# A change to a kernel

A Trainium2 kernel in raw Bass. Each change is traced through the code before it is run; then its result is given, and at the end why.

## The inputs

From the reference program:

~~~python
kernel_name = 'mk_gnn_preln_d2_gnn_r8_99d4df'
~~~

The reference program's inputs, by name, type and shape:

~~~text
x: float32 [6250, 256]
src: int32 [206250]
dst: int32 [206250]
edge_type_8: int32 [206250]
L0_gnn_weight: float32 [8, 256, 256]
L0_gnn_bias: float32 [256]
L1_gnn_W: float32 [256, 256]
L1_gnn_b: float32 [256]
~~~

## The kernel

This version passes the check below. Parts that the changes do not touch are left out, as marked.

~~~python
import concourse.bass as bass
from concourse import mybir
from contextlib import ExitStack
P = 128
LOT = 3
WIN = 16
LOTS = 11
LEADIN = 3
SUB = 8
SPAN = 4
PAIR = 2
PAD_DST = 30000.0
# ... lines 13 to 23 left out
RING0 = 7
HOTS = 5
AHEAD = 4
LOT_BANKS = 2
LOTS_PER_BANK = 2
NHOT = 8
WRAP = 3
COUNT_BANK = 2
NCOUNT = 3
IOTA_BANK = 5
LEAD = 3
# ... lines 35 to 41 left out
DIRECT = 4
LATE_TILE = 30
WIDE = 8
# ... lines 45 to 50 stand in the diff
        self.nb = d // P
        self.cps = LOT * LOTS
        self.chunks = -(-e // P)
        self.segs = -(-self.chunks // self.cps)
        self.tiles = -(-n // P)
        self.kt = -(-(self.segs + 1) * LOTS // P)
        self.ncol = self.kt * P * LOT
        self.cols = self.segs * self.cps + LOT
        self.nw = P // SUB
        self.nsub = self.tiles * self.nw
        self.sets = -(-self.nsub // P)
# ... lines 62 to 64 left out
        assert ends[-1] == self.tiles
        self.batch = [(e - m, e) for e, m in zip(ends, BATCHES)]
        ends = [sum(GROUPS[:g + 1]) for g in range(self.groups)]
        assert ends[-1] == self.tiles == self.segs and max(GROUPS) == GROUP
        self.group = [(e - m, e) for e, m in zip(ends, GROUPS)]
        self.last_rows = n - P * (self.tiles - 1)
    def group_of(self, t):
        return next(g for g, (a, end) in enumerate(self.group) if a <= t < end)
def seg_start(s):
    return LEADIN + LOTS * s if s else 0
def seg_of(n):
    return max((n - LEADIN) // LOTS, 0)
def ahead(value):
    return not isinstance(value, int) or value > 0
def program(nc, x, src, dst, etype, w0, b0, w1, b1, out):
    f32, bf16, i32, i16 = mybir.dt.float32, mybir.dt.bfloat16, mybir.dt.int32, mybir.dt.int16
    ALU, ACT, AX = mybir.AluOpType, mybir.ActivationFunctionType, mybir.AxisListType
    D = Dims(x.shape[0], src.shape[0], x.shape[1], w0.shape[0])
    N, E, DF, R, NB, KT, T = D.n, D.e, D.d, D.rel, D.nb, D.kt, D.tiles
    DF3 = 3 * DF
    LIM = 2 * P - WIN
# ... lines 86 to 93 left out
    with whole:
        def sb(name, shape, dt, ctx=whole):
            return ctx.enter_context(nc.sbuf_tensor(name, shape, dt))
        def sem(name, ctx=whole):
            return ctx.enter_context(nc.semaphore(name))
        ident = sb("ident", [P, P], f32)
        identb = sb("identb", [P, P], bf16)
        ones = sb("ones", [P, P], bf16)
        iota = sb("iota", [P, R * WIN], bf16)
        iota4 = sb("iota4", [P, P, SPAN], bf16)
        LE = LOT * P
        eps = sb("eps", [P, 1], f32)
        bias0 = sb("bias0", [1, DF], f32)
        w0t = sb("w0t", [P, R, NB, DF], f32)
# ... lines 108 to 113 left out
        ps_slot = whole.enter_context(nc.psum_tensor("ps_slot", [P, 6, 512], f32))
        ps_proj = whole.enter_context(nc.psum_tensor("ps_proj", [P, 512], f32))
        ps_aux = whole.enter_context(nc.psum_tensor("ps_aux", [P, 512], f32))
        with ExitStack() as pro:
# ... lines 118 to 160 left out
            def _(eng):
# ... lines 162 to 169 left out
                def put_ends():
# ... lines 171 to 173 left out
                    for i in range(2):
                        eng.dma_start(ends_d[i, 0:D.ncol].rearrange("(k p q) -> p k q", p=P, q=LOT),
                                      ends[:, i, :].rearrange("p (k q) -> p k q", q=LOT)).then_inc(S["endw"], 16)
# ... lines 177 to 183 left out
                def get_starts():
                    eng.wait_ge(S["offw"], 16)
                    row = offs_d.rearrange("(o k) p -> o (k p)", o=1)[:, 0:D.segs * LOTS].rearrange("o (s j) -> o s j", j=LOTS)
                    eng.dma_start(offr[:, :, 0:LOTS], row).then_inc(S["offrd"], 16)
# ... lines 188 to 203 left out
            def _(eng):
# ... lines 205 to 223 left out
                def root(li):
                    a, b = XL[li]
                    eng.wait_ge(S["agg"], li + 1)
                    eng.activation(rs[:, a:b], mv[:, a:b, 1], ACT.Sqrt, bias=eps[:, :]).then_inc(S["sd"], 1)
# ... lines 228 to 235 left out
                def cast_edges():
                    eng.wait_ge(S["ld_e"], 16 * 3 * n_edma)
                    eng.activation(ef[3][:, :, :], er[0][:, :, :], ACT.Copy).then_inc(S["cast"], 1)
                    eng.activation(ef[0][:, :, :], er[1][:, :, :], ACT.Copy).then_inc(S["cast"], 1)
                def sum_unsorted():
                    eng.wait_ge(S["unsorted"], 1)
                    eng.activation(unsorted[:, :, :], unsorted[:, :, :], ACT.Relu, accum_out=nbad[:, 2:3]).then_inc(S["unsorted"], 1)
                def copy_keys(i):
# ... lines 244 to 247 left out
                    eng.activation(dest[:, k * LE:k * LE + m * LOT].rearrange("p (l q) -> p q l", q=LOT),
                                   ps_slot[:, i % 6, 0:LE].rearrange("p (q l) -> p q l", q=LOT)[:, :, 0:m], ACT.Copy).then_inc(S["acp"], 1)
# ... lines 250 to 264 left out
            def _(eng):
# ... lines 266 to 270 left out
                eng.iota(chunk_id[:, :], [[P, KT]], base=0, channel_multiplier=1).then_inc(S["const"], 1)
                eng.memset(ident[:, :], 0.0).then_inc(S["cnst0"], 1)
# ... lines 273 to 293 left out
                eng.tensor_tensor(unsorted[:, :, 0:LE - 1], ef[3][:, :, 0:LE - 1], ef[3][:, :, 1:LE], ALU.subtract).then_inc(S["unsorted"], 1)
            @block.vector
            def _(eng):
                seg_f, base, rel, orig = (small[:, i, :] for i in range(4))
# ... lines 298 to 321 left out
                def edge_keys():
                    bc = small[:, 1, :].unsqueeze(2).to_broadcast([P, KT, LE])
                    step(eng.tensor_tensor(ef[2][:, :, :], ef[3][:, :, :], bc, ALU.subtract))
                    eng.scalar_tensor_tensor(ef[1][:, :, :], er[2][:, :, :], float(WIN), ef[2][:, :, :], ALU.mult, ALU.add).then_inc(S["edge"], 1)
# ... lines 326 to 351 left out
                def check_part(n):
# ... lines 353 to 369 left out
                    elif n == 6:
                        eng.tensor_tensor(cnt_in[:, :], nbad[:, 0:1], nbad[:, 4:5], ALU.subtract).then_inc(S["inw"], 1)
# ... lines 372 to 397 left out
            def _(eng):
# ... lines 399 to 401 left out
                for a in (0, 1):
                    for k in range(KT):
                        if ahead(n - 5):
                            eng.wait_ge(S["acp"], n - 5)
                        if n == KT:
                            eng.wait_ge(S["edge"], 1)
                            eng.transpose(ps_proj[0:KT, 0:P], small[:, 2, :], ident[:, :]).then_inc(S["rtp"], 1)
# ... lines 409 to 427 left out
def finishing(nc, D, layer, V, ctx, path):
# ... lines 429 to 431 left out
    R = D.rel if first else 1
    NB, DF, DF3, T = D.nb, D.d, 3 * D.d, D.tiles
    xres, ps_proj, dinv = V.get("xres"), V["ps_proj"], V["dinv"]
    def sb(name, shape, dt):
        return ctx.enter_context(nc.sbuf_tensor(f"{name}_{path}{layer}", shape, dt))
    def sem(name):
        return ctx.enter_context(nc.semaphore(f"{path}{layer}_{name}"))
# ... lines 439 to 457 left out
    def tile_io(eng, t, n=None):
# ... lines 459 to 479 left out
    def finish_act(eng, t):
# ... lines 481 to 485 left out
        eng.activation(h32[:, :], x1[:, :], ACT.Relu, scale=ab[:, 0:1], bias=ab[:, 1:2]).then_inc(E["h32"], 1)
# ... lines 487 to 489 left out
        eng.activation(hs[:, 0:DF], h32[:, :], ACT.Copy).then_inc(E["hi"], 1)
        eng.wait_ge(E["r1"], t + 1)
        eng.activation(hs[:, DF:2 * DF], r1[:, :], ACT.Copy).then_inc(E["mid"], 1)
    def finish_dve(eng, t, n=None):
        n = t if n is None else n
        if first:
# ... lines 496 to 516 left out
            eng.tensor_tensor(r1[:, :], h32[:, :], hs[:, 0:DF], ALU.subtract).then_inc(E["r1"], 1)
            eng.wait_ge(E["r1"], t + 1)
            eng.wait_ge(E["mid"], t + 1)
            eng.tensor_tensor(hs[:, 2 * DF:DF3], r1[:, :], hs[:, DF:2 * DF], ALU.subtract).then_inc(E["lo"], 1)
        else:
            scale(eng, t, n)
            leaky(eng, n)
            residual(eng, n)
    def scale(eng, t, n):
# ... lines 526 to 537 left out
    def project(eng, t, part, act_share=True):
# ... lines 539 to 544 left out
        if first:
            if part == 0:
                eng.matmul(ps_proj[:, 0:DF], V["onef"][:, :], V["bias0"][:, :], start=True, stop=False)
            for r in range(part * R // 2, (part + 1) * R // 2):
                for b in range(NB):
                    last = eng.matmul(ps_proj[:, 0:DF], tile_in[:, b, r, :], V["w0t"][:, r, b, :], start=False,
                                      stop=(r == R - 1 and b == NB - 1))
# ... lines 552 to 556 left out
    return dict(tile_in=tile_in, hs=hs, E=E, s_proj=s_proj, s_x1=s_x1, s_cpv=s_cpv, s_cpa=s_cpa, s_mark=s_mark,
                tile_io=tile_io, finish_act=finish_act, finish_dve=finish_dve, scale=scale, leaky=leaky, residual=residual, project=project)
class Plan:
# ... lines 560 to 581 stand in the diff
        counted = [FIRST_WIN + (end * D.nw - 1) * last_window // D.nsub + LEAD + 9 for _, end in D.group]
        self.look, self.fetch, self.count_at, self.key_at, self.turn_at = {}, {}, {}, {}, {}
        self.degree_out, self.degree_in = {}, {}
        for b in range(D.sets):
            due = FIRST_WIN + b * P * last_window // D.nsub
# ... lines 587 to 594 left out
            self.turn_at[due - 14 if b else FIRST_SET + 10] = b
        self.turn_win = {}
        for n, b in self.turn_at.items():
# ... lines 598 to 603 stand in the diff
        started = set()
        self.moved = None
        pe, n, half = 0.0, 0, 0
# ... lines 607 to 613 stand in the diff
            while (half or todo) and pe + 1.2 <= limit and len(self.pieces.get(n, ())) < (2 if n < self.counts_end else 4):
                if n < self.counts_end and (n in self.pieces or n - 1 in self.pieces):
                    break
                if not half:
                    u = self.choose(D, n, todo, counted, stored)
# ... lines 619 to 639 left out
        self.group_done = {g: max(i for i, u in enumerate(self.units) if u[0] == g) for g in range(D.groups)}
        ready = sorted((max(self.last_slot[self.group_done[g]] + 1, self.tail + 2), t)
                       for g, (a, end) in enumerate(D.group) for t in range(a, end))
        order = [u for n in sorted(self.pieces) for u in self.pieces[n]]
        early = sum(len(self.pieces[n]) for n in self.pieces if n < self.counts_end)
        self.bank = [0 if i < early else (i - early) % 4 for i in range(len(order))]
        self.before = [max([j for j in range(i) if self.bank[j] == self.bank[i]], default=None) for i in range(len(order))]
        self.fin, slot, here = {}, self.tail, 0
        self.order = [t for _, t in ready]
        for k, (r, t) in enumerate(ready):
            if r > slot:
                slot, here = r, 0
            elif here == 4:
# ... lines 653 to 658 left out
    def place_widening(self, D):
        self.wide = [(u, t) for u, x in enumerate(self.units) for t in range(BATCHES[x[1]])]
        self.wide_first, self.used_first = [], []
        for u, x in enumerate(self.units):
# ... lines 663 to 667 left out
        for i, (u, t) in enumerate(self.wide):
            free = self.last_slot[self.wide[i - WIDE][0]] if i >= WIDE else 0
            n = self.first_slot[u] - WIDEN_AHEAD - 1
            sooner = 1 if n < self.counts_end or self.nlot <= n <= self.nlot + 2 else 0
            slot = max(slot, free, self.first_slot[u] - WIDEN_AHEAD - sooner)
            if slot < self.counts_end and len(self.widen.get(slot, ())) == WIDEN_MOST:
                slot += 1
            self.widen.setdefault(slot, []).append(i)
    def place_counts(self):
        self.count_buf, self.count_before, self.count_turn = [], [], []
        last = {}
        turns = [0] * 5
        for u in range(len(self.units)):
            n = self.first_slot[u]
            allowed = 2 if n < self.counts_end + 4 else 3 if n < self.nlot + 5 else 5
            buf = min(range(allowed), key=lambda i: last.get(i, -1))
            self.count_buf.append(buf)
            self.count_before.append(last.get(buf))
# ... lines 686 to 688 left out
    def choose(self, D, n, todo, counted, stored):
# ... lines 690 to 695 left out
        ready = [u for u in todo if n >= max(counted[u[0]], stored[u[1]]) and fits(*u)]
# ... lines 697 to 699 left out
        return min(ready, key=lambda u: (u[1] != now, u[1], u[0]))
def both_layers(nc, D, V):
# ... lines 702 to 704 left out
    R, NB, DF, DF3, T, SEGS = D.rel, D.nb, D.d, 3 * D.d, D.tiles, D.segs
    DF2 = 2 * DF
    NQ = NB * R
    W = R * WIN
    LIM = 2 * P - WIN
# ... lines 710 to 714 left out
    PL = Plan(D)
    idxT, iota, iota4, ident, identb, dinv, ps_slot, ps_proj, ps_aux = (
        V[k] for k in ("idxT", "iota", "iota4", "ident", "identb", "dinv", "ps_slot", "ps_proj", "ps_aux"))
    table1, x1_d = V["table1"], V["x1_d"]
    sums_d = nc.dram_tensor("sums_d", (P, NB, D.group[EARLY_GROUPS][0] * P), f32).ap()
# ... lines 720 to 722 left out
    dense_bank = (ps_aux[:, :], ps_slot[:, COUNT_BANK + 3, :], ps_slot[:, COUNT_BANK + 2, :], ps_slot[:, COUNT_BANK + 1, :])
    close_bank = (ps_slot[:, 0, 0:DF], ps_slot[:, 1, 0:DF], ps_slot[:, 2, 0:DF], ps_proj[:, 0:DF])
    NCLOSE = len(close_bank)
    with ExitStack() as ctx:
        def sb(name, shape, dt):
            return ctx.enter_context(nc.sbuf_tensor(f"{name}_f", shape, dt))
# ... lines 729 to 736 stand in the diff
        hs = sb("hs", [P, 2, DF2], f32)
        st6 = sb("st6", [P, 6], f32)
        mv = sb("mv", [P, 2], f32)
# ... lines 740 to 769 left out
        sums_e = sb("sums_e", [P, NB, EC], f32)
# ... lines 771 to 773 left out
        w_half = R // 2 * NB * DF
        w_raw = [home.rearrange("p (r b d) -> p r b d", r=R // 2, b=NB)
# ... lines 776 to 781 left out
        sums_l = staged[:, :].bitcast(f32)[:, 0:NB * LC].rearrange("p (b c) -> p b c", b=NB)
        sums_h = hots[:, 0:2 * NB * HC].bitcast(f32).rearrange("p (b c) -> p b c", b=NB)
# ... lines 784 to 791 left out
        numbers = ps_slot[:, IOTA_BANK, :].bitcast(bf16)
        lo_numbers = numbers[:, 0:SPAN * P].rearrange("p (l s) -> p l s", s=SPAN)
        m_numbers = numbers[:, SPAN * P:SPAN * P + MW]
        turned_numbers = ps_slot[:, COUNT_BANK, :].bitcast(bf16)
        number_rows = hots[:, 0:(SPAN + 1) * P]
        bias_all = iota4[:, :, :].rearrange("p l s -> p (l s)").bitcast(f32)
        s_iota = sem("iota")
# ... lines 799 to 806 left out
        s_wc = sem("weights_copied")
        s_bias = sem("bias_loaded")
# ... lines 809 to 814 stand in the diff
        s_pe = sem("lot_summed")
        s_acc = sem("lot_added")
# ... lines 817 to 826 left out
        s_hot = sem("hot")
        s_cnt = sem("counted")
        s_ev = sem("evacuated")
# ... lines 830 to 842 left out
        s_st = [sem(f"stored{i}") for i in range(2)]
# ... lines 844 to 852 left out
        def chunks_of(n):
            return min(LOT, D.chunks - LOT * n)
        def clears(s):
            return (s - 1) % WRAP > 0 and seg_start(s) + CLEAR_AT < PL.nlot
        def ring_ops(s):
            return sum((1 if r % WRAP == 0 else 0) * 2 + (1 if clears(r) else 0) for r in range(1, s))
        def ring_before(s):
            if s == 0:
                return 0
            return ring_ops(s) + (1 if s % WRAP == 0 else 0)
        def block_of(t):
            return (t % WRAP) * P
        FILLS = -(-LOTS // LOTS_PER_BANK)
        FILLS0 = -(-seg_start(1) // LOTS_PER_BANK)
        def fill_of(n):
            s = seg_of(n)
            return (FILLS0 + (s - 1) * FILLS if s else 0) + (n - seg_start(s)) // LOTS_PER_BANK
# ... lines 870 to 878 stand in the diff
        def parts_of(t):
            return 1 if t in (0, T - 1) else 2
# ... lines 881 to 896 left out
        def count_bank(w):
            return ps_slot[:, COUNT_BANK + w % NCOUNT, :]
        def turned(b):
# ... lines 900 to 914 left out
        last_rows = rows[:, 0:BATCHES[-1] * DF2].rearrange("p (t d) -> p t d", d=DF2)
# ... lines 916 to 930 left out
        STAGE_C = {PL.chain_at(t)[2]: t for t in range(T)}
# ... lines 932 to 934 left out
        def _(eng):
            eng.iota(iota_m[:, :], [[int(FAR), PAIR], [1, T]], base=0, channel_multiplier=0,
# ... lines 937 to 948 left out
            for n in range(PL.nlot):
# ... lines 950 to 954 left out
                if n >= RING0:
                    eng.wait_ge(s_pe, n - RING0 + 1)
                for c in range(chunks_of(n)):
                    eng.indirect_dma_start(rows0[:, k, c, :], None, V["table0"],
                                           bass.IndirectOffsetOnAxis(ap=idxT[:, n * LOT + c:n * LOT + c + 1], axis=0)).then_inc(s_rows[k], 16)
# ... lines 960 to 969 left out
        def _(eng):
# ... lines 971 to 996 left out
            def load_counts(u):
# ... lines 998 to 1001 left out
                elif PL.count_buf[u] == 2:
                    eng.wait_ge(s_cnt, D.nsub)
# ... lines 1004 to 1013 left out
            def move_back():
# ... lines 1015 to 1018 left out
                eng.wait_ge(s_cnt, D.nsub)
# ... lines 1020 to 1054 left out
            loaded_u, loaded_k, stored = 0, 0, 0
            for n in range(PL.slots + 4):
# ... lines 1057 to 1064 left out
                if n - 1 in STAGE_C:
                    store(STAGE_C[n - 1])
                    stored = STAGE_C[n - 1] + 1
# ... lines 1068 to 1088 left out
        def _(eng):
            def wrap(s):
                eng.wait_ge(s_acc, seg_start(s))
                eng.activation(acc[:, :, 0:P], acc[:, :, WRAP * P:(WRAP + 1) * P], ACT.Copy).then_inc(s_ring, 1)
            def clear(a, done):
                eng.activation(acc[:, :, a:a + P], ident[:, :].unsqueeze(1).to_broadcast([P, NQ, P]), ACT.Copy, scale=0.0).then_inc(done, 1)
# ... lines 1095 to 1097 left out
            def evacuate(w):
# ... lines 1099 to 1103 left out
                eng.activation(staging[:, h % 2, :, (w % HSUB) * SUB:(w % HSUB + 1) * SUB],
                               count_bank(w)[:, 0:SPAN * MW].rearrange("p (d t) -> p t d", t=T), ACT.Copy).then_inc(s_ev, 1)
            def copy_keys(b):
                if b >= 2:
                    eng.wait_ge(s_hot, P * (b - 1))
                eng.wait_ge(s_tp, b + 1)
                keys, lows = (turned(b)[:, i * SPAN * P:(i + 1) * SPAN * P].rearrange("p (s w) -> p s w", s=SPAN) for i in range(2))
                eng.activation(key_e[:, b % 2, :, :, :].rearrange("p w s q -> p s w q"),
                               keys.unsqueeze(3).to_broadcast([P, SPAN, P, 2]), ACT.Copy).then_inc(s_ke, 1)
                eng.activation(lo_e[:, b % 2, :, :].rearrange("p w s -> p s w"), lows, ACT.Copy).then_inc(s_ke, 1)
# ... lines 1114 to 1116 left out
            def store_others(h):
                a, b = own_columns(h)
                flat = staging[:, h % 2, :, :].rearrange("p t w -> p (t w)")
                eng.wait_ge(s_ev, (h + 1) * HSUB)
# ... lines 1121 to 1131 left out
            def stage_b(t):
# ... lines 1133 to 1135 left out
                eng.activation(hs[:, t % 2, DF:DF2], x_home(t), ACT.Relu, scale=ab[:, 0:1], bias=ab[:, 1:2]).then_inc(E["h32"], 1)
                eng.wait_ge(E["h32"], t + 1)
                if D.batch[-1][0] <= t < T - 1:
                    eng.wait_ge(s_pe, (PL.nlot - 1) // RING0 * RING0 + 1)
                eng.activation(parts_home(t)[:, 0:DF].bitcast(f32r), hs[:, t % 2, DF:DF2], ACT.Copy).then_inc(E["hi"], 1)
            def widen(i):
# ... lines 1142 to 1150 left out
                eng.activation(wide_of(i, u).rearrange("p (h c) -> p h c", c=HW), counts, ACT.Copy).then_inc(s_wide, 1)
            def build_gap(n):
                if n >= 2:
                    eng.wait_ge(s_oh, n - 1)
                for c in range(LOT):
                    last = eng.activation(gap[:, n % 2, c, :], iota[:, :], ACT.Abs, scale=-1.0, bias=V["key"][:, n * LOT + c:n * LOT + c + 1])
                last.then_inc(s_gap, 1)
            def build_onehot(n):
# ... lines 1159 to 1165 stand in the diff
            def copy_numbers():
                eng.wait_ge(s_nt, 1)
                eng.activation(number_rows[:, 0:SPAN * P], turned_numbers[:, 0:SPAN * P], ACT.Copy).then_inc(s_nr, 1)
                eng.activation(number_rows[0:MW, SPAN * P:(SPAN + 1) * P], turned_numbers[0:MW, SPAN * P:(SPAN + 1) * P], ACT.Copy).then_inc(s_nr, 1)
            build_gap(0)
            for n in range(AHEAD):
                build_gap(n + 1)
                build_onehot(n)
                if n == 0:
# ... lines 1175 to 1182 stand in the diff
                    copy_keys(PL.turn_at[n - 1])
                for w in PL.win.get(n - LEAD - 2, ()):
                    if w % HSUB == HSUB - 1:
                        store_own(w // HSUB)
                for w in PL.win.get(n - LEAD, ()):
                    evacuate(w)
# ... lines 1189 to 1197 stand in the diff
                        clear_tile(s - 1)
                if 2 <= n < R + 2:
                    copy_weights(n - 2)
# ... lines 1201 to 1204 left out
                for w in PL.win.get(n - LEAD, ()):
                    if w % HSUB == HSUB - 1:
                        store_others(w // HSUB)
                for i in PL.widen.get(n, ()):
                    widen(i)
        @block.vector
        def _(eng):
            def values(a, most, why):
                return nc.values_load_multi_w_load_instructions(
                    a, engines=(mybir.EngineType.DVE,), min_val=0, max_val=most, skip_runtime_bounds_check_because=why)[1]
            def starts(s):
# ... lines 1216 to 1222 stand in the diff
                    eng.wait_ge(s_zero, 2)
                if n == seg_start(1):
                    eng.wait_ge(s_zero, WRAP + 1)
                if s > 0 and n == seg_start(s):
                    eng.wait_ge(s_ring, ring_before(s))
                a = block_of(s)
# ... lines 1229 to 1234 stand in the diff
                eng.wait_ge(s_xt[t % 2], 16 * (t // 2 + 1))
                eng.tensor_tensor(x_home(t), x_home(t), bias_all, ALU.add).then_inc(E["xb"], 1)
            def stage_a(t):
# ... lines 1238 to 1257 left out
            def stage_c(t):
                eng.wait_ge(E["hi"], t + 1)
                eng.tensor_tensor(parts_home(t)[:, DF:DF2].bitcast(f32r), hs[:, t % 2, DF:DF2], parts_home(t)[:, 0:DF], ALU.subtract).then_inc(E["lo"], 1)
            def first_record(b):
                m = min(P, D.nsub - b * P)
# ... lines 1263 to 1269 left out
            def offsets(b, step):
# ... lines 1271 to 1285 left out
                if step == len(PARTS) - 1:
# ... lines 1287 to 1291 left out
                    eng.tensor_tensor(degrees[:, b % 2, :], n_less[:, 1:SUB + 1], n_less[:, 0:SUB], ALU.subtract).then_inc(s_deg, 1)
# ... lines 1293 to 1305 left out
            def build_hot(w):
                b, k = divmod(w, P)
# ... lines 1308 to 1312 left out
                eng.tensor_tensor(hot_m[:, w % NHOT, :, :].rearrange("p s (m q) -> p s m q", q=2),
                                  m_numbers.rearrange("p (m q) -> p m q", q=2).unsqueeze(1).to_broadcast([P, SPAN, MW // 2, 2]),
                                  key_e[:, b % 2, k, :, :].unsqueeze(2).to_broadcast([P, SPAN, MW // 2, 2]), ALU.is_equal)
                eng.tensor_tensor(hot_lo[:, w % NHOT, :, :], lo_numbers,
                                  lo_e[:, b % 2, k, :].unsqueeze(1).to_broadcast([P, P, SPAN]), ALU.is_equal).then_inc(s_hot, 1)
            def add_own(h):
                eng.wait_ge(s_ev, (h + 1) * HSUB)
# ... lines 1320 to 1323 left out
            def add_dense(u, half):
# ... lines 1325 to 1331 left out
                if first and g >= 2 * EARLY_GROUPS:
                    eng.wait_ge(s_cnt, D.nsub)
# ... lines 1334 to 1364 left out
            first_record(0)
            eng.wait_ge(s_iota, 1)
# ... lines 1367 to 1380 stand in the diff
                    stage_a(STAGE_A[n])
                if n in STAGE_B:
# ... lines 1383 to 1387 left out
                if n == PL.counts_end + 1:
                    eng.wait_ge(s_cnt, D.nsub)
                    eng.memset(xlast, 0.0).then_inc(E["x0"], 1)
                for w in PL.win.get(n - LEAD - 1, ()):
                    if w % HSUB == HSUB - 1:
                        add_own(w // HSUB)
                if n in PL.count_at:
# ... lines 1395 to 1400 stand in the diff
                    close(k)
                    if k >= T - DIRECT:
                        add_x1(k)
        @block.tensor
        def _(eng):
            def sum_lot(n):
# ... lines 1407 to 1421 stand in the diff
                    if t == 0:
                        eng.wait_ge(s_wc, R)
                    eng.wait_ge(s_acc, min(seg_start(t + 1), PL.nlot))
                    if t > 0:
                        eng.wait_ge(E["x1"], t)
                for r in range(part * R // 2, (part + 1) * R // 2):
                    for b in range(NB):
                        last = eng.matmul(ps_proj[:, 0:DF], acc[:, b * R + r, a:a + P], V["w0t"][:, r, b, :], start=(r == 0 and b == 0),
                                          stop=(r == R - 1 and b == NB - 1))
                if part == 1:
                    last.then_inc(s_proj, 1)
            def count(w):
                eng.wait_ge(s_hot, w + 1)
                if w >= NCOUNT:
                    eng.wait_ge(s_ev, w - NCOUNT + 1)
# ... lines 1437 to 1442 left out
            def turn_keys(b):
                eng.wait_ge(s_kw, 2 * (b + 1))
                if PL.turn_win[b] >= NCOUNT:
                    eng.wait_ge(s_ev, PL.turn_win[b] - NCOUNT + 1)
                for k, of in enumerate((key_w, lo_w)):
                    for i in range(SPAN):
                        last = eng.transpose(turned(b)[:, (k * SPAN + i) * P:(k * SPAN + i + 1) * P], of[:, i, :], identb[:, :])
                last.then_inc(s_tp, 1)
            def dense(u, half):
# ... lines 1452 to 1457 left out
                elif half == 0:
# ... lines 1459 to 1461 left out
                elif PL.bank[i]:
                    eng.wait_ge(s_ev, D.nsub)
# ... lines 1464 to 1473 left out
            def dense_first_of_last(u):
# ... lines 1475 to 1483 left out
                for half, t in steps:
# ... lines 1485 to 1495 left out
                    elif half == 1:
                        last.then_inc(s_used, 1)
            def project1(k):
# ... lines 1499 to 1503 left out
                else:
                    eng.wait_ge(s_acc, PL.nlot)
# ... lines 1506 to 1508 left out
                for b in range(NB):
                    last = eng.matmul(o, home[:, b, a:a + P], w1s[:, b, :], start=(b == 0), stop=(b == NB - 1))
                last.then_inc(s_pj, 1)
            def turn_weights(r):
# ... lines 1513 to 1516 left out
                for ib in range(NB):
                    for ob in range(NB):
                        last = eng.transpose(weight_bank[r % 2][:, ib * DF + ob * P:ib * DF + (ob + 1) * P],
                                             w_raw[r * 2 // R][:, r % (R // 2), ob, ib * P:(ib + 1) * P], ident[:, :])
# ... lines 1521 to 1530 left out
            def keep_clock(n):
                done = [piece_no(u, half) for m in range(n) for u, half in PL.pieces.get(m, ())]
                if done:
                    eng.wait_ge(s_da, max(done) + 1)
                for _ in range(FILL[2]):
# ... lines 1536 to 1542 stand in the diff
                if 1 <= n < R + 1:
                    turn_weights(n - 1)
                if n in PL.project:
                    project(*PL.project[n])
                if n == PL.nlot:
                    project(T - 1, 0)
                    project(T - 1, 1)
                for w in PL.win.get(n - LEAD, ()):
                    count(w)
                if n in PL.turn_at:
                    turn_keys(PL.turn_at[n])
                for u, half in PL.pieces.get(n, ()):
                    if u != PL.stash[LAST][2]:
# ... lines 1556 to 1561 stand in the diff
    f32, bf16, i32 = mybir.dt.float32, mybir.dt.bfloat16, mybir.dt.int32
    ALU, AX = mybir.AluOpType, mybir.AxisListType
    first = layer == 0
    R = D.rel if first else 1
    NB, DF, DF3, T, E_, CH = D.nb, D.d, 3 * D.d, D.tiles, D.e, D.chunks
    SW = DF + 4
    NROW = T * P * R
    idxT, ps_slot, ps_aux, dinv, ident = (V[k] for k in ("idxT", "ps_slot", "ps_aux", "dinv", "ident"))
# ... lines 1570 to 1573 left out
    with ExitStack() as ctx:
        def sb(name, shape, dt):
            return ctx.enter_context(nc.sbuf_tensor(f"{name}_a{layer}", shape, dt))
        def sem(name):
            return ctx.enter_context(nc.semaphore(f"a{layer}_{name}"))
        xres = sb("xres", [P, T, DF], f32) if first else None
        onef = sb("onef", [1, P], f32)
        w1s = sb("w1s", [P, NB, DF], f32) if not first else None
        bias1 = sb("bias1", [P, DF], f32) if not first else None
        w_raw = sb("w_raw", [P, R, NB, DF], f32) if first else None
# ... lines 1584 to 1614 left out
        with nc.Block() as block:
# ... lines 1616 to 1727 left out
            def _(eng):
                if first:
                    for r in range(R):
                        eng.wait_ge(s_wt, r + 1)
                        eng.activation(V["w0t"][:, r, :, :].rearrange("p b o -> p (b o)"), ps_slot[:, r % 4, 0:NB * DF],
                                       mybir.ActivationFunctionType.Copy).then_inc(s_wc, 1)
# ... lines 1734 to 1749 left out
        with nc.Block() as block:
# ... lines 1751 to 1765 left out
            def _(eng):
                def body(t):
                    if ahead(CH + 1 + t):
                        eng.wait_ge(s_new, CH + 1 + t)
                    for i in range(R * NB):
                        r, b = divmod(i, NB)
                        last = eng.transpose(ps_slot[:, i // 4, (i % 4) * P:(i % 4 + 1) * P], big[:, r, b * P:(b + 1) * P], ident[:, :])
                    last.then_inc(s_tp, 1)
                    for part in range(2):
                        F["project"](eng, t, part, act_share=False)
# ... lines 1776 to 1780 left out
            def _(eng):
                eng.sem_inc(s_free, 1)
                def body(t):
# ... lines 1784 to 1796 left out
                    per = 4 // NB
                    for q in range(-(-R // per)):
                        m = min(per, R - q * per)
                        last = eng.tensor_copy(tin[:, q * per:q * per + m, :, :],
                                               ps_slot[:, q, 0:m * NB * P].rearrange("p (r b w) -> p r b w", r=m, b=NB))
# ... lines 1802 to 1805 left out
_INS = ['x', 'src', 'dst', 'edge_type_8', 'L0_gnn_weight', 'L0_gnn_bias', 'L1_gnn_W', 'L1_gnn_b']
def kernel(**inputs):
    import numpy as _np
# ... lines 1809 to 1815 stand in the diff
        arrays[f"in_{name}_dram"] = a
        args.append(nc.dram_tensor(f"in_{name}_dram", a.shape, _mybir.dt.from_np(a.dtype), kind="ExternalInput").ap())
# ... lines 1818 to 1822 left out
~~~

## The check

Each version is built for the chip and then run in the instruction-level simulator with its race detector on. The run must end, and the outputs must be finite and agree with the reference within bounds. A version can fail by a data race, a semaphore race, a deadlock, NaN or inf, wrong values, a read of memory that it has not written, or a refusal by the build. The simulator fills memory that was never written with NaN and refuses most reads of bytes that still belong to an earlier tile. The race detector takes semaphore waits and drains, with what follows from them, as order. Queue order serves between TensorE's matmuls and transposes, except in the row-tile case below; on another engine it does not order a compute instruction's write after an earlier compute instruction's read, whatever the distance. It also counts as data races, when nothing orders them, two engines on one PSUM bank and 32-partition quadrant, reads included; two matmuls from different row tiles of one tiling mode into one bank and quadrant; and two Pool instructions in which different Q7 cores both read or both write the same 16 partitions, the cores being counted from each operand's start partition. A wait on an engine's compute instruction covers its earlier compute instructions. Most reads of SBUF or PSUM bytes last written under another tensor's name are refused, padding included.

## Change 1, to the kernel above

~~~diff
--- before.py
+++ after.py
@@ -45,6 +45,8 @@
 WIDEN_AHEAD = 2
 WIDEN_MOST = 3
 CLEAR_AT = 8
+TURNED_FROM = 29
+HIGHS = 2
 class Dims:
     def __init__(self, n, e, d, rel):
         self.n, self.e, self.d, self.rel = n, e, d, rel
@@ -560,22 +562,24 @@
     def project_at(self, t):
         base = seg_start(t + 1)
         if t == self.tiles - 2:
-            return base + 1, base + 2
-        return base + (1 if t >= LATE_TILE else 3), base + (3 if t >= LATE_TILE else 7)
+            return base + 2, base + 3
+        return base + (2 if t >= LATE_TILE else 3), base + (4 if t >= LATE_TILE else 7)
     def chain_at(self, t):
         if t == self.tiles - 1:
             base = self.nlot + 1
         elif t == self.tiles - 2:
-            base = seg_start(t + 1) + 3
+            base = seg_start(t + 1) + 4
         else:
-            base = seg_start(t + 1) + (5 if t >= LATE_TILE else 9)
+            base = seg_start(t + 1) + (6 if t >= LATE_TILE else 9)
         return base, base + 1, base + 2
     def __init__(self, D):
         self.tiles = D.tiles
         self.nlot = -(-D.chunks // LOT)
         self.tail = self.nlot + SEAM
+        self.turned = (seg_start(TURNED_FROM), seg_start(D.segs - 1))
         last_window = D.nsub * 3 // 8
         self.counts_end = FIRST_WIN + last_window + LEAD + 4
+        assert self.counts_end <= self.turned[0]
         self.win = {}
         for w in range(D.nsub):
             self.win.setdefault(FIRST_WIN + w * last_window // D.nsub, []).append(w)
@@ -598,6 +602,7 @@
             self.turn_win[b] = min(w for m, ws in self.win.items() if m + LEAD > n for w in ws)
         self.project = {n: (t, part) for t in range(D.tiles - 1) for part, n in enumerate(self.project_at(t))}
         stored = [self.chain_at(end - 1)[2] + (5 if end > LATE_TILE else 7) for _, end in D.batch]
+        stored[-2] -= 2
         stored[-1] = self.nlot + SEAM
         self.units, self.stash, self.pieces = [], [], {}
         todo = {(g, b) for g in range(D.groups) for b in range(D.batches)}
@@ -607,7 +612,7 @@
         while todo or half or n < self.tail:
             pe = max(pe, n * PACE)
             if n < self.nlot:
-                pe += 1.3 + 0.28 * len(self.win.get(n - LEAD, ())) + (3.45 if n in self.project else 0.0)
+                pe += (0.9 if self.turned[0] <= n < self.turned[1] else 1.3) + 0.28 * len(self.win.get(n - LEAD, ())) + (3.45 if n in self.project else 0.0)
             elif n == self.nlot:
                 pe += 7.0
             limit = (n + 1) * PACE + (3.0 if n < self.nlot else 0.0)
@@ -729,8 +734,10 @@
         def sem(name):
             return ctx.enter_context(nc.semaphore(f"f_{name}"))
         acc = sb("acc", [P, NQ, (WRAP + 1) * P], f32)
-        rows = sb("rows", [P, RING0 * LOT * DF], f32)
-        rows0 = rows[:, :].rearrange("p (k c d) -> p k c d", c=LOT, d=DF)
+        LR = LOT * DF
+        rows = sb("rows", [P, (RING0 + HIGHS) * LR], f32)
+        rows0 = rows[:, 0:RING0 * LR].rearrange("p (k c d) -> p k c d", c=LOT, d=DF)
+        summed = sb("summed", [P, 2, LOTS_PER_BANK * DF], f32)
         onehot = sb("onehot", [P, HOTS, LOT, W], f32)
         gap = sb("gap", [P, 2, LOT, W], bf16)
         xt = sb("xt", [P, 2, DF], f32)
@@ -809,6 +816,11 @@
         s_rows = [sem(f"rows{k}") for k in range(RING0)]
         s_gap = sem("gap")
         s_oh = sem("onehot")
+        s_oht = sem("onehot_turned")
+        s_high = sem("rows_high")
+        s_low = sem("rows_low")
+        s_sum = sem("sums_out")
+        s_turn = sem("sums_turned")
         s_deg = sem("degrees")
         s_do = [sem(f"degrees_out{b}") for b in range(D.sets)]
         s_di = [sem(f"degrees_in{b}") for b in range(D.sets)]
@@ -870,9 +882,28 @@
         def lots_until(f):
             s, i = (0, f) if f < FILLS0 else ((f - FILLS0) // FILLS + 1, (f - FILLS0) % FILLS)
             return min(seg_start(s) + (i + 1) * LOTS_PER_BANK, seg_start(s + 1), PL.nlot)
+        N1, N2 = PL.turned
+        F1, F2 = fill_of(N1), fill_of(N2)
+        TURN_BANK = 1
+        SUM_BANKS = (IOTA_BANK, 0)
+        def is_turned(n):
+            return N1 <= n < N2
+        def lot_bank(f):
+            if f < F1:
+                return f % LOT_BANKS
+            if f < F2:
+                return TURN_BANK
+            return (f - F2) % LOT_BANKS
         def lot_part(n):
             a = (n - seg_start(seg_of(n))) % LOTS_PER_BANK * NQ * WIN
-            return ps_slot[:, fill_of(n) % LOT_BANKS, a:a + NQ * WIN]
+            return ps_slot[:, lot_bank(fill_of(n)), a:a + NQ * WIN]
+        def first_lot(f):
+            return lots_until(f - 1)
+        def sum_part(n):
+            f = fill_of(n)
+            return ps_slot[:, SUM_BANKS[(f - F1) % 2], (n - first_lot(f)) * DF:(n - first_lot(f) + 1) * DF]
+        def high_of(n):
+            return (RING0 + n % HIGHS) * LR
         weight_bank = (ps_proj, ps_aux)
         def look_of(t):
             return t * D.nw // P
@@ -1159,7 +1190,20 @@
                 eng.wait_ge(s_gap, n + 1)
                 if n >= HOTS:
                     eng.wait_ge(s_pe, n - HOTS + 1)
-                eng.activation(onehot[:, n % HOTS, :, :], gap[:, n % 2, :, :], ACT.Relu, scale=-1.0, bias=1.0).then_inc(s_oh, 1)
+                eng.activation(onehot[:, n % HOTS, :, :].bitcast(f32r), gap[:, n % 2, :, :], ACT.Relu, scale=-1.0, bias=1.0).then_inc(s_oh, 1)
+            def high_part(n):
+                k = n % RING0
+                eng.wait_ge(s_rows[k], 16 * LOT * (n // RING0 + 1))
+                if n >= N1 + HIGHS:
+                    eng.wait_ge(s_pe, n - HIGHS + 1)
+                eng.activation(rows[:, high_of(n):high_of(n) + LR].bitcast(f32r), rows[:, k * LR:(k + 1) * LR], ACT.Copy).then_inc(s_high, 1)
+            def take_sums(f):
+                until = lots_until(f)
+                width = (until - first_lot(f)) * DF
+                eng.wait_ge(s_pe, until)
+                if f >= F1 + 2:
+                    eng.wait_ge(s_turn, f - 1 - F1)
+                eng.activation(summed[:, f % 2, 0:width], ps_slot[:, SUM_BANKS[(f - F1) % 2], 0:width], ACT.Copy).then_inc(s_sum, 1)
             def copy_weights(r):
                 eng.wait_ge(s_wt, r + 1)
                 eng.activation(V["w0t"][:, r, :, :].rearrange("p b o -> p (b o)"), weight_bank[r % 2][:, :], ACT.Copy).then_inc(s_wc, 1)
@@ -1175,8 +1219,12 @@
                     copy_numbers()
                 clear(n * P, s_zero)
             for n in range(PL.slots):
-                if n + AHEAD < PL.nlot:
-                    if n + AHEAD + 1 < PL.nlot:
+                if is_turned(n):
+                    high_part(n)
+                if is_turned(n - 1) and n == lots_until(fill_of(n - 1)):
+                    take_sums(fill_of(n - 1))
+                if n + AHEAD < N1:
+                    if n + AHEAD + 1 < N1:
                         build_gap(n + AHEAD + 1)
                     build_onehot(n + AHEAD)
                 if n - 1 in PL.turn_at:
@@ -1189,9 +1237,10 @@
                 s = seg_of(n)
                 j = n - seg_start(s)
                 if n < PL.nlot and s > 0:
-                    if j == 0 and s % WRAP == 0:
+                    late = 2 if s > TURNED_FROM else 0
+                    if j == late and s % WRAP == 0:
                         wrap(s)
-                    if j == 2 and s % WRAP == 0:
+                    if j == late + 2 and s % WRAP == 0:
                         eng.wait_ge(s_ring, ring_before(s))
                         clear(WRAP * P, s_ring)
                     if j == CLEAR_AT and clears(s):
@@ -1216,7 +1265,10 @@
                 return values(V["offr"][0:1, s, 0:LOTS], LIM, "the window starts are clamped to 0..LIM when they are computed")
             def accumulate(n, off):
                 s, j = seg_of(n), n % LOTS
-                eng.wait_ge(s_pe, lots_until(fill_of(n)))
+                if is_turned(n):
+                    eng.wait_ge(s_turn, fill_of(n) - F1 + 1)
+                else:
+                    eng.wait_ge(s_pe, lots_until(fill_of(n)))
                 if n > 0:
                     eng.wait_ge(s_acc, n)
                 if n == 0:
@@ -1229,6 +1281,17 @@
                 win = acc[:, :, a:a + 2 * P][:, :, bass.ds(off[j], WIN)]
                 part = lot_part(n).rearrange("p (q w) -> p q w", w=WIN)
                 eng.tensor_tensor(win, part, win, ALU.add).then_inc(s_acc, 1)
+            def build_turned(n):
+                if n >= HOTS:
+                    eng.wait_ge(s_pe, n - HOTS + 1)
+                for c in range(LOT):
+                    last = eng.tensor_scalar(onehot[:, n % HOTS, c, :].bitcast(f32r), iota[:, :], V["key"][:, n * LOT + c:n * LOT + c + 1], None, ALU.is_equal)
+                last.then_inc(s_oht, 1)
+            def low_part(n):
+                k = n % RING0
+                eng.wait_ge(s_high, n - N1 + 1)
+                eng.tensor_tensor(rows[:, k * LR:(k + 1) * LR].bitcast(f32r), rows[:, k * LR:(k + 1) * LR],
+                                  rows[:, high_of(n):high_of(n) + LR], ALU.subtract).then_inc(s_low, 1)
             def add_bias(t):
                 if t == 0:
                     eng.wait_ge(s_bias, 16)
@@ -1367,14 +1430,18 @@
             off = None
             lots_added = 0
             for n in range(PL.slots):
-                ended = n - 1
-                if 0 <= ended < PL.nlot and ended + 1 == lots_until(fill_of(ended)):
-                    for lot in range(lots_added, ended + 1):
-                        s, j = divmod(lot, LOTS)
-                        if j == 0:
-                            off = starts(s)
-                        accumulate(lot, off)
-                    lots_added = ended + 1
+                if is_turned(n):
+                    low_part(n)
+                for ended in (n - 2, n - 1):
+                    if is_turned(ended) != (ended == n - 2):
+                        continue
+                    if 0 <= ended < PL.nlot and ended + 1 == lots_until(fill_of(ended)):
+                        for lot in range(lots_added, ended + 1):
+                            s, j = divmod(lot, LOTS)
+                            if j == 0:
+                                off = starts(s)
+                            accumulate(lot, off)
+                        lots_added = ended + 1
                 for u, half in PL.pieces.get(n - 1, ()):
                     add_dense(u, half)
                 if n in STAGE_A:
@@ -1395,6 +1462,8 @@
                     offsets(*PL.count_at[n])
                 if n in PL.key_at:
                     window_keys(*PL.key_at[n])
+                if N1 <= n + 2 < PL.nlot:
+                    build_turned(n + 2)
                 for w in PL.win.get(n, ()):
                     build_hot(w)
                 for k in PL.fin.get(n - 1, ()):
@@ -1407,15 +1476,46 @@
                 o = lot_part(n)
                 k = n % RING0
                 eng.wait_ge(s_rows[k], 16 * (LOT * (n // RING0) + chunks_of(n)))
-                eng.wait_ge(s_oh, n + 1)
+                if n < N1:
+                    eng.wait_ge(s_oh, n + 1)
+                else:
+                    eng.wait_ge(s_oht, n - N1 + 1)
                 f = fill_of(n)
-                if f >= LOT_BANKS:
+                if f in (F2, F2 + 1):
+                    eng.wait_ge(s_sum, F2 - F1)
+                    if f == F2 + 1:
+                        eng.wait_ge(s_acc, N2)
+                elif f >= LOT_BANKS:
                     eng.wait_ge(s_acc, lots_until(f - LOT_BANKS))
                 for b in range(NB):
                     for c in range(chunks_of(n)):
                         last = eng.matmul(o[:, b * W:(b + 1) * W], rows0[:, k, c, b * P:(b + 1) * P], onehot[:, n % HOTS, c, :],
                                           start=(c == 0), stop=(c == chunks_of(n) - 1))
                 last.then_inc(s_pe, 1)
+            def sum_turned(n):
+                f = fill_of(n)
+                eng.wait_ge(s_low, n - N1 + 1)
+                eng.wait_ge(s_oht, n - N1 + 1)
+                if f == F1:
+                    eng.wait_ge(s_hot, D.nsub)
+                elif f == F1 + 1:
+                    eng.wait_ge(s_acc, N1)
+                else:
+                    eng.wait_ge(s_sum, f - F1 - 1)
+                k = n % RING0
+                for c in range(LOT):
+                    for i, a in enumerate((high_of(n), k * LR)):
+                        last = eng.matmul(sum_part(n), onehot[:, n % HOTS, c, :].bitcast(f32r), rows[:, a + c * DF:a + (c + 1) * DF].bitcast(f32r),
+                                          start=(c == 0 and i == 0), stop=(c == LOT - 1 and i == 1))
+                last.then_inc(s_pe, 1)
+            def turn_sums(f):
+                eng.wait_ge(s_sum, f - F1 + 1)
+                eng.wait_ge(s_acc, first_lot(f))
+                for n in range(first_lot(f), lots_until(f)):
+                    for b in range(NB):
+                        a = (n - first_lot(f)) * DF + b * P
+                        last = eng.transpose(lot_part(n)[:, b * P:(b + 1) * P], summed[:, f % 2, a:a + P], ident[:, :])
+                last.then_inc(s_turn, 1)
             def project(t, part):
                 a = block_of(t)
                 if part == 0:
@@ -1536,7 +1636,9 @@
                     eng.matmul(ps_aux[:, 0:P], identb[:, :], identb[:, :], start=True, stop=True)
             turn_numbers()
             for n in range(PL.slots):
-                if n < PL.nlot:
+                if is_turned(n):
+                    sum_turned(n)
+                elif n < PL.nlot:
                     sum_lot(n)
                 if FILL[0] <= n < FILL[1] and n not in PL.pieces and n - 1 not in PL.pieces and n not in PL.project:
                     keep_clock(n)
@@ -1556,6 +1658,8 @@
                         dense(u, half)
                     elif half == 0:
                         dense_first_of_last(u)
+                if is_turned(n - 1) and n == lots_until(fill_of(n - 1)):
+                    turn_sums(fill_of(n - 1))
                 for k in PL.fin.get(n, ()):
                     project1(k)
 def aggregate_any(nc, D, layer, V):
@@ -1809,7 +1913,7 @@
     import concourse.bacc as _bacc
     from concourse import mybir as _mybir
     from concourse.bass_utils import run_bass_kernel_spmd as _run
-    nc = _bacc.Bacc("TRN2", target_bir_lowering=False, num_devices=1)
+    nc = _bacc.Bacc("TRN2", target_bir_lowering=False, num_devices=1, dynamic_dma_scratch_size=8192)
     arrays, args = {}, []
     for name in _INS:
         a = _np.ascontiguousarray(inputs[name])
~~~

### Trace

1. Hunks in diff order.
- Constants: `TURNED_FROM = 29`, `HIGHS = 2`.
- `project_at` and `chain_at` shift by a slot. `self.turned` is new, with an assert on `counts_end`. `stored[-2]` drops by 2. The PE pace in the planner is 0.9 in the turned slots.
- SBUF: `rows` grows by `HIGHS * LR`, and `summed` is new. Semaphores `s_oht`, `s_high`, `s_low`, `s_sum`, `s_turn` are new.
- Banks: `lot_bank`, `TURN_BANK = 1`, `SUM_BANKS = (IOTA_BANK, 0)`, `sum_part`, `high_of`.
- ScalarE: `high_part`, `take_sums`; `build_onehot` stops at N1; wrap and clear are later for s > 29.
- VectorE: `accumulate` waits on `s_turn` for turned lots; `build_turned`, `low_part`; turned fills are accumulated one slot later.
- TensorE: `sum_lot` waits change; `sum_turned`, `turn_sums` are new.
- The builder gets `dynamic_dma_scratch_size=8192`.

2. Sizes. `weight_bank[...][:, :]` is 512 wide and feeds NB*DF columns with DF = NB*128, so NB = 2, DF = 256. R = 8, W = 128, NQ*WIN = 256. Two lots fill one bank, and `LOTS_PER_BANK * DF` = 512 fp32 = 2048 B, also one bank. LR = 768. N1 = seg_start(29) = 3 + 319 = 322. FILLS = 6, FILLS0 = 2, F1 = 2 + 28*6 = 170. F2 is 2 + 6k, thus even. With T = 32 as an illustration, N2 = 344 and F2 = 182.

3. Space. `rows` grows 2*768*4 = 6144 B, `summed` adds 2*512*4 = 4096 B. The scratch argument is halved against the 16 KiB that the Trainium skill's SBUF page gives, so the net growth is about 2 KiB. The total cannot be formed from the printed lines, and nothing printed shows an overflow.

4. Row ring and high parts. Lot 322 has k = 0. `high_part` waits `s_rows[0] >= 16*3*47`, which is all 47 uses of that slot. `high_of(322)` is slot 7, 323 is slot 8, 324 reuses slot 7 and waits `s_pe >= 323`. PE lot 322 waited `s_low`, so the DVE read in `low_part(322)` is covered too. The gather into slot k for lot n+7 waits `s_pe >= n+1`, which follows PE, hence DVE and ACT. `low_part` waits `s_high >= n-N1+1` before overwriting the low copy. This ring closes at both ends.

5. One-hot ring. Does DVE overwrite an ACT one-hot still in use? `build_turned(322)` runs in slot 320 and waits `s_pe >= 318`, so lot 317 (same slot, 322 % 5 = 2) is done. ACT builds only n < 322. `sum_turned(322)` waits `s_oht >= 1`; ordinary lots from N2 wait `s_oht >= n-N1+1` and `build_turned` continues to nlot. Counts agree.

6. Bank 1 and bank 0 hand-over. Fill 169 used bank 1; `turn_sums(170)` waits `s_acc >= 322`, so it has been read. Fill 171 sums into bank 0, last used by fill 168, and waits `s_acc >= 322`. At F2 `lot_bank` is 0; the wait `s_sum >= F2-F1` covers ACT's last read of bank 0. At F2+1 bank 1 waits `s_acc >= N2`. F2+2 waits `lots_until(F2)`. These are ordered.

7. Accumulation and deadlock. Fill 170 holds lots 322 and 323. PE finishes 323 in slot 323; ACT's `take_sums(170)` runs in slot 324; PE's `turn_sums(170)` is late in slot 324; DVE accumulates in slot 325. `accumulate` waits `s_turn >= 1`. Segment 30 needs a wrap (30 % 3 = 0); it is issued on ACT at slot 335, and DVE adds lots 333 and 334 at slot 336. No cycle is seen in these lines.

8. Bank 5. `SUM_BANKS[0]` is `IOTA_BANK` = 5, so even fills 170, 172, ... sum there. The first one waits `s_hot >= D.nsub`, which retires `build_hot`'s reads of `m_numbers` and `lo_numbers`. Is bank 5 used by anything else after counting? The unchanged line reads `dense_bank = (ps_aux[:, :], ps_slot[:, COUNT_BANK + 3, :], ...)`. `COUNT_BANK + 3` = 2 + 3 = 5. It is the same physical bank over all 512 columns.

9. When is dense bank index 1 used? `self.bank = [0 if i < early else (i - early) % 4 ...]`: pieces from `counts_end` on rotate 0, 1, 2, 3, so every fourth goes to bank 5. The new assert puts `counts_end <= 322`, so all pieces in turned slots are of the rotating kind. The planner prices turned slots at 0.9 and still runs `while (half or todo) and pe + 1.2 <= limit` there, up to 4 pieces per slot. The exact list depends on `GROUPS` and `BATCHES`, which are left out, but the lowered price has an effect only through pieces placed during or just after these slots.

10. Ordering of the two users. PE in slot n issues `sum_turned(n)`, then its `dense` pieces. Take fill 172, lots 324 and 325: `sum_turned(324)` opens bank 5, and a dense piece with index 1 in slot 324 or 325 writes the same bank with its own group. ACT's `take_sums(172)` waits only `s_pe >= 326`. The printed `dense` wait for a nonzero bank is `s_ev, D.nsub`; no printed wait on `s_sum` stands there, and `s_sum` did not exist before this diff, which touches no line of `dense`. So a dense write can land before or during ACT's read of the sums.

11. The opposite direction: DVE's `add_dense` for slot n-1's pieces runs in slot n. `sum_turned` for a later even fill waits `s_low`, `s_oht` and `s_sum >= f-F1-1`, and none on `s_da`. `low_part(n)` and `build_turned(n)` both precede the `add_dense` call for slot n-1's pieces in DVE order, so their counts do not cover it. PE may then write bank 5 while VectorE reads the dense result. The Trainium skill's PSUM page says a TensorE write and a VectorE or ScalarE access to one bank and quadrant collide, and that one group's `first_mm` clears another's bits there. PE queue order does not protect readers on other engines.

12. Weighing. Row, one-hot, and bank 0/1 paths close. Bank 5 is shared by turned sums and rotating dense pieces with no mutual wait. Wrong sums would follow as well, but the race detector should meet the unordered accesses first. Left-out lines could spare it only if no index-1 piece fell near the even turned fills, which is unlikely at this rotation. The forecast is a data race on PSUM bank 5.

Verdict before the run: it fails with a data race (chance of passing: 10 in 100).

### Result

The version failed with a data race.

~~~text
PsumBankConflict: PSUM bank conflict (core 0): Activation READ(ps_slot) and the earlier PE WRITE(ps_slot) both use PSUM bank 5, partitions 0-31, and nothing orders them: the earlier instruction is PE instruction #7012 and engine Activation is only synchronized with PE instructions through #7006.
Prior Instruction I-38913 :  PE Matmult out=[dt.float32@ps_slot_set+2560:[[3072, 128], [1, 512]]] in=[dt.float32r@wide_f_set+2560:[[4096, 128], [1, 512]], dt.float32r@stash_f_set+4992:[[5120, 128], [1, 128]]] start_tensor_calc=False stop_tensor_calc=True tile_size=(128, 128) tile_position=(0, 0)  update:S[f_dense]++1
Current Instruction I-13159 : ACT Activation wait:S[f_lot_summed]>=324 out=[dt.float32@summed_f_set+512:[[1024, 128], [1, 512]]] in=[dt.float32@ps_slot_set+2560:[[3072, 128], [1, 512]], 0, 1, 0] func=ActivationFunctionType.Copy  update:S[f_sums_out]++1
~~~

## Trying a fix

Steps 8 and 10 found it. ACT reads bank 5 (2560 = 5 * 512) after `s_pe >= 324`; PE #7012, past #7006, is a dense piece. Step 2's F1 should be 175, since seg_start(1) is 14. Bank 2 is idle between counting and closing.

~~~diff
--- before.py
+++ after.py
@@ -886,5 +886,5 @@
         F1, F2 = fill_of(N1), fill_of(N2)
         TURN_BANK = 1
-        SUM_BANKS = (IOTA_BANK, 0)
+        SUM_BANKS = (COUNT_BANK, 0)
         def is_turned(n):
             return N1 <= n < N2
@@ -1498,5 +1498,5 @@
                 eng.wait_ge(s_oht, n - N1 + 1)
                 if f == F1:
-                    eng.wait_ge(s_hot, D.nsub)
+                    eng.wait_ge(s_ev, D.nsub)
                 elif f == F1 + 1:
                     eng.wait_ge(s_acc, N1)
~~~

Dense pieces keep banks 7, 5, 4 and 3; the sums take banks 2 and 0. `s_ev >= D.nsub` covers ScalarE's last read of bank 2, and that count is reached before lot 322. `project1` returns to bank 2 only from the tail, after TensorE waited for every `s_sum`. No space or count changes. The risk is a left-out user of bank 2, or a later fault that this early stop hid, such as a value bound. Chance of passing: 82 in 100.

The patched version passed the check.

The pass confirms that moving the odd fills' sums to `COUNT_BANK` removes the conflict. That bank 2 is "idle between counting and closing" was partly a guess, since left-out lines could use it; the run met no conflict there. The wait on `s_ev` is the order that the new bank needs. No part of the change and none of its turned slots is given up. The patched version was not run on a chip.

## Why change 1 failed

The deciding rule is in the check and in the Trainium skill's PSUM page: two engines on one bank and quadrant must be ordered, even after the data have been produced. In the earlier passing kernel the lot sums used banks 0 and 1, outside `dense_bank`, so nothing of theirs met the dense pieces. By that page a chip can be harmed too: such a collision raises an error and spoils reads, and the dense write covers all 512 columns of the sums (not run).

The trace in hindsight. The forecast was right; steps 8 to 10 decided it. Step 2's fill numbers are false: "FILLS0 = 2" is ceil(14/2) = 7, which moves F1 to 175, makes F2 odd, and turns the illustrative "F2 = 182" into 187. Step 6: "Fill 169 used bank 1" and "last used by fill 168": the last user of bank 1 is fill 173 and that of bank 0 is fill 174, and the fills called 170 and 171 are 175 and 176; the waits still cover both. Step 7's "Fill 170" is likewise 175. Step 8: "even fills" should be odd ones, as the offset 512 in `summed` confirms; so should the "even" fills of steps 11 and 12.

Step 10: "fill 172, lots 324 and 325" and "`s_pe >= 326`": the second fill after the first holds 326 and 327 and waits 328; lot 324 sums into bank 0. "Only" is false too: from `F1 + 2` on `take_sums` also waits on `s_turn`, here for 1, but that covers PE no further than the turns of the first fill, so a later dense piece stays unordered.

Dense placement and the rest of `dense` rested on left-out lines; the message settles the ACT pair. Step 11's PE against VectorE pair was not shown by any run; the patched version removes it with the bank change.

To carry over. When a change gives a PSUM bank a new user, list every alias of that bank, including index arithmetic such as `COUNT_BANK + 3`, and check that any two accesses by different engines to one 32-partition quadrant of it, reads included, are ordered by waits or drains, directly or through other instructions.
